# A change to a kernel

A Trainium2 kernel in raw Bass. Each change is traced through the code before it is run; then its result is given, and at the end why.

## The inputs

From the reference program:

~~~python
kernel_name = 'mk_adj_ffn_d1_adj_r2_e5c3f9'
_drawn_inputs = setup_inputs
def setup_inputs(seed: int=0):
    np.random.seed(seed)
    _w = jnp.asarray
    def _rec_inputs():
        import jax
        import jax.numpy as jnp
        _gk = jax.random.key(seed)
        x = -0.0002928 + 1 * jax.random.normal(jax.random.fold_in(_gk, 1), (2048, 512), jnp.float32)
        _w = (1.0 + jnp.arange(2048, dtype=jnp.float32)) ** (-0.5)
        _w = _w / _w.mean()
        _pij = jnp.clip(0.0078125 * _w[:, None] * _w[None, :], 0.0, 1.0)
        _a = jax.random.uniform(jax.random.fold_in(_gk, 2), (2048, 2048)) < _pij
        _af = _a.astype(jnp.float32)
        adj = _af
        return (x, adj)
    x, adj = _rec_inputs()
    def _L0_gnn_setup():
        import jax, jax.numpy as jnp
        import numpy as np
        N = 2048
        D_IN = 512
        H = 16
        DH = D_IN // H
        ALPHA = 0.2
        MASK_VAL = -65500.0
        key = jax.random.key(seed)
        ks = jax.random.split(key, 7)
        x = jax.random.normal(ks[0], (N, D_IN), dtype=jnp.float32)
        adj = jax.random.randint(ks[1], (N, N), 0, 2).astype(jnp.float32)
        s = 1.0 / np.sqrt(D_IN)
        W_seq = jax.random.normal(ks[2], (D_IN, D_IN), dtype=jnp.float32) * s
        a1 = jax.random.normal(ks[3], (DH,), dtype=jnp.float32) / np.sqrt(DH)
        a2 = jax.random.normal(ks[4], (DH,), dtype=jnp.float32) / np.sqrt(DH)
        W_out = jax.random.normal(ks[5], (D_IN, D_IN), dtype=jnp.float32) * s
        b_out = jax.random.normal(ks[6], (D_IN,), dtype=jnp.float32) * 0.01
        return {'x': x, 'adj': adj, 'W_seq': W_seq, 'a1': a1, 'a2': a2, 'W_out': W_out, 'b_out': b_out}
    _L0_gnn_all = _L0_gnn_setup()
    _L0_gnn_in = {k: v for k, v in _L0_gnn_all.items() if k in ('W_seq', 'a1', 'a2', 'W_out', 'b_out')}
    del _L0_gnn_all
    def _L0_ffn_setup():
        import jax, jax.numpy as jnp
        import numpy as np
        NUM_EXPERTS = 8
        CAPACITY_FACTOR = 1.0
        key = jax.random.key(seed)
        k1, k2, k3, k4 = jax.random.split(key, 4)
        B, S, D, E, F = (8, 1024, 512, NUM_EXPERTS, 2048)
        x = jax.random.normal(k1, (B, S, D), dtype=jnp.float32)
        router_w = jax.random.normal(k2, (D, E), dtype=jnp.float32) * D ** (-0.5)
        w1 = jax.random.normal(k3, (E, D, F), dtype=jnp.float32) * D ** (-0.5)
        w2 = jax.random.normal(k4, (E, F, D), dtype=jnp.float32) * F ** (-0.5)
        return {'x': x, 'router_w': router_w, 'w1': w1, 'w2': w2}
    _L0_ffn_all = _L0_ffn_setup()
    _L0_ffn_in = {k: v for k, v in _L0_ffn_all.items() if k in ('router_w', 'w1', 'w2')}
    del _L0_ffn_all
    return {'x': x, 'adj': adj, 'L0_gnn_W_seq': _L0_gnn_in['W_seq'], 'L0_gnn_a1': _L0_gnn_in['a1'], 'L0_gnn_a2': _L0_gnn_in['a2'], 'L0_gnn_W_out': _L0_gnn_in['W_out'], 'L0_gnn_b_out': _L0_gnn_in['b_out'], 'L0_ffn_router_w': _L0_ffn_in['router_w'], 'L0_ffn_w1': _L0_ffn_in['w1'], 'L0_ffn_w2': _L0_ffn_in['w2']}
def setup_inputs(seed=0):
    import zlib
    import numpy as np
    out = dict(_drawn_inputs(seed))
    spreads = {}
    factors = {'L0_gnn_b_out': 4.136}
    for name, (base, spread) in spreads.items():
        noise = np.random.default_rng([zlib.crc32(name.encode()), seed]).standard_normal(out[name].shape)
        drawn = base * np.exp(spread * noise) if base else spread * noise
        out[name] = jnp.asarray(drawn.astype(out[name].dtype))
    for name, factor in factors.items():
        out[name] = (out[name] * factor).astype(out[name].dtype)
    return out
~~~

## The kernel

This version passes the check below. Parts that the changes do not touch are left out, as marked.

~~~python
from contextlib import ExitStack
import concourse.bass as bass
from concourse import mybir
ALU = mybir.AluOpType
ACT = mybir.ActivationFunctionType
AX = mybir.AxisListType
F32 = mybir.dt.float32
BF16 = mybir.dt.bfloat16
F16 = mybir.dt.float16
I32 = mybir.dt.int32
U8 = mybir.dt.uint8
F8 = mybir.dt.float8e4
U32 = mybir.dt.uint32
P = 128
EPS = 1e-5
ALPHA = 0.2
LO = 2048.0
SHIFT = 256.0
STEEP = 2.0 ** 100
EDGE = 112.0
OFF = 4096
DVE_TILES = (2, 5, 7, 10, 12, 15)
def live(t, back, tiles):
    return not isinstance(t, int) or 0 <= t - back < tiles
def wait(eng, sem, count):
    if not isinstance(count, int) or count > 0:
        eng.wait_ge(sem, count)
class Steps:
    def __init__(self, eng, sem):
        self.eng, self.sem, self.base, self.n = eng, sem, 0, 0
    def done(self, ins):
        ins.then_inc(self.sem, 1)
        self.n += 1
        self.eng.wait_ge(self.sem, self.base + self.n)
def in_pairs(eng, tiles, first, last, body, steps=None, per=0):
    for t in range(first):
        body(t, t % 2)
    loops = (tiles - first) // 2
    if steps:
        start, steps.n, before = steps.base, 0, steps.n
        start = start + before
    with eng.Fori(0, loops) as i:
        for k in range(2):
            if steps:
                steps.base, steps.n = start + i * (2 * per) + k * per, 0
            body(i * 2 + (first + k), k)
            assert not steps or steps.n == per, (steps.n, per)
    if steps:
        steps.base, steps.n = start + loops * 2 * per, 0
    for t in range(tiles, last):
        body(t, t % 2)
def gnn_moe(nc, x, adj, W_seq, a1, a2, W_out, b_out, router_w, w1, w2, out):
    N, D = x.shape
    DH = a1.shape[0]
    H = D // DH
    E, _, F = w1.shape
    C = N // E
    T = N // P
    DK = D // P
    FT = F // P
    CT = C // P
    DC = DH + 1
    VC = 2 * DC
    ROW = D + 4
    ACT_TILES = [j for j in range(T) if j not in DVE_TILES]
    NT, NM = 5, 8
    assert len(ACT_TILES) % NT == 0 and T % NM == 0
    s1T_dram = nc.dram_tensor("s1T_dram", (H, N), F32, kind="Internal").ap()
    slots_dram = nc.dram_tensor("slots_dram", (E * C, ROW), F32, kind="Internal").ap()
    with ExitStack() as ctx:
        def sem(name):
            return ctx.enter_context(nc.semaphore(name))
        CONST = 14336
        SIZE = 212608
        arena = ctx.enter_context(nc.sbuf_tensor("arena", [P, SIZE // 4], F32))
        cursor = [0]
        start_of = {}
        def at(offset, name, shape, dt):
            size = {F32: 4, I32: 4, U32: 4, BF16: 2, F16: 2, U8: 1, F8: 1}[dt]
            n = size
            for s in shape[1:]:
                n *= s
            start_of[name] = offset
            cursor[0] = offset + (n + 31) // 32 * 32
            assert cursor[0] <= SIZE, (name, cursor[0])
            return nc.alloc_sbuf_tensor_at(name, shape, dt, offset=ARENA + offset)
        def after(name, shape, dt):
            return at(cursor[0], name, shape, dt)
        ARENA = 16512
# ... lines 90 to 95 left out
        scores = after("scores", [P, T, 2 * H], F32)
        uu = after("uu", [P, H, T, 2], F32)
        uuV = after("uuV", [P, H, T, 2], F32)
        AA = after("AA", [P, H, T, 2], F32)
# ... lines 100 to 128 left out
        seq = after("seq", [P, T, D], F32)
# ... lines 130 to 145 left out
        rows = at(CONST, "rows", [P, T, ROW], F32)
        wout_sb = after("wout_sb", [P, DK, D], F32)
        bout_bc = after("bout_bc", [P, D], F32)
        heads = [after(f"heads{k}", [P, D], F32) for k in range(2)]
        headsT = [after(f"headsT{k}", [P, DK, P], F32) for k in range(2)]
        z = [after(f"z{k}", [P, D], F32) for k in range(2)]
        xn2 = [after(f"xn2_{k}", [P, D], F32) for k in range(2)]
        xn2T = [after(f"xn2T{k}", [P, DK, P], F32) for k in range(2)]
        assert cursor[0] <= start_of["hid"], (cursor[0], start_of["hid"])
        w1_sb = [at(start_of["seq"], "w1_sb0", [P, DK, F], F32)]
        w2_sb = [after("w2_sb0", [P, FT, D], F32)]
        w1_sb.append(at(start_of["wout_sb"], "w1_sb1", [P, DK, F], F32))
        w2_sb.append(after("w2_sb1", [P, FT, D], F32))
        assert cursor[0] <= start_of["tables0"], (cursor[0], start_of["tables0"])
        slot_rows = [at(start_of["tables0"], "slot_rows0", [P, ROW], F32)]
        slot_rows += [after(f"slot_rows{k}", [P, ROW], F32) for k in range(1, 2 * CT)]
        slot_xn = [after(f"slot_xn{k}", [P, D], F32) for k in range(CT)]
        y = [after(f"y{k}", [P, D], F32) for k in range(CT)]
        ez = [after(f"ez{k}", [P, D], F32) for k in range(2)]
        assert cursor[0] <= start_of["seq"], (cursor[0], start_of["seq"])
        xT = [at(CONST, "xT0", [P, DK, C], F32), after("xT1", [P, DK, C], F32)]
        hT = after("hT", [P, FT, C], F32)
        assert cursor[0] <= start_of["wout_sb"]
        rt = [at(start_of["heads0"] + 512 * k, f"rt{k}", [P, T, E], F32) for k in range(8)]
        rt1 = [at(start_of["heads0"] + 4096 + 64 * k, f"rt1_{k}", [P, T], F32) for k in range(6)]
        cum_b = at(start_of["heads0"] + 4608, "cum_b", [P, T, E], BF16)
        oh_b = at(start_of["heads0"] + 4864, "oh_b", [P, T, E], BF16)
        ps = ctx.enter_context(nc.psum_tensor("ps", [P, 8, 512], F32))
        node_ps = ps[:, :, :].rearrange("p b (i c) -> p (b i) c", i=2)
        pool_step, dve_step = sem("pool_step"), sem("dve_step")
        consts = sem("consts")
        wseq_in, a_in, slot_init_out = sem("wseq_in"), sem("a_in"), sem("slot_init_out")
# ... lines 178 to 194 left out
        head_done = sem("head_done")
        post_in, rows_in = sem("post_in"), sem("rows_in")
        heads_ready, heads_turned, headsT_ready = sem("heads_ready"), sem("heads_turned"), sem("headsT_ready")
        proj_product, z_ready, ez_ready = sem("proj_product"), sem("z_ready"), sem("ez_ready")
        xn2_ready, xn2_turned, xn2T_ready = sem("xn2_ready"), sem("xn2_turned"), sem("xn2T_ready")
        logit_product, logits_ready, x1_out = sem("logit_product"), sem("logits_ready"), sem("x1_out")
        top_gap, top_exp, onehot_ready = sem("top_gap"), sem("top_exp"), sem("onehot_ready")
        counts_ready, slots_ready, scattered = sem("counts_ready"), sem("slots_ready"), sem("scattered")
        token_number = sem("token_number")
        waited = sem("waited")
        w_in = [[sem(f"w{m}_in{k}") for k in range(2)] for m in (1, 2)]
        slot_in = [sem(f"slot_in{k}") for k in range(2)]
        sx_ready, sx_turned, xT_ready = sem("sx_ready"), sem("sx_turned"), sem("xT_ready")
        h_product, h_ready, y_product, y_ready = sem("h_product"), sem("h_ready"), sem("y_product"), sem("y_ready")
        y_out = [sem(f"y_out{c}") for c in range(CT)]
        def wait_apart(eng, sem, count):
            wait(eng, sem, count)
            if not isinstance(count, int):
                eng.sem_inc(waited, 1)
        block = ctx.enter_context(nc.Block())
        @block.sync
        def _(sp):
            sp.dma_start(wseq_sb[:], W_seq.rearrange("(k p) n -> p k n", p=P)).then_inc(wseq_in, 16)
            for i, a in enumerate((a1, a2)):
                sp.dma_start(a_bc[:, i, :], a.rearrange("(o d) -> o d", o=1).broadcast_to([P, DH])).then_inc(a_in, 16)
            sp.dma_start(router_sb[:], router_w.rearrange("(k p) e -> p k e", p=P)).then_inc(a_in, 16)
            def load(t, k):
                wait(sp, xn_ready, t - 1)
                sp.dma_start(x_in[k][:], x[bass.ds(t * P, P), :]).then_inc(x_loaded[k], 16)
                wait(sp, deg_ready, t - 1)
                sp.dma_start(adj_in[k][:], adj[bass.ds(t * P, P), :]).then_inc(adj_loaded[k], 16)
            in_pairs(sp, T, 2, T, load)
            sp.wait_ge(consts, 8)
            sp.dma_start(slots_dram.rearrange("(n p) r -> p n r", p=P),
                         slot_init[:].unsqueeze(1).broadcast_to([P, T, ROW])).then_inc(slot_init_out, 16)
            sp.wait_ge(s1T_ready, 4)
            sp.dma_start(s1T_dram, s1T[:]).then_inc(s1T_out, 16)
            sp.wait_ge(s1T_out, 16)
            sp.wait_ge(slot_init_out, 16)
            sp.wait_ge(seq_ready, T)
            def load_a(h, k):
                wait(sp, mask_ready, (h - 1) * T)
                sp.dma_start(a_row[k][:], s1T_dram[bass.ds(h, 1), :].broadcast_to([P, N])).then_inc(a_row_in[k], 16)
            in_pairs(sp, H, 2, H, load_a)
            sp.wait_ge(head_summed, 2 * H)
            for t in range(T):
                sp.dma_start(rows[:, t, 0:D], x[t * P:(t + 1) * P, :]).then_inc(rows_in, 16)
                if t == 0:
                    sp.dma_start(wout_sb[:], W_out.rearrange("(k p) n -> p k n", p=P)).then_inc(post_in, 16)
                    sp.dma_start(bout_bc[:], b_out.rearrange("(o d) -> o d", o=1).broadcast_to([P, D])).then_inc(post_in, 16)
            def load_w(e, k):
                sp.dma_start(w1_sb[k][:], w1[bass.ds(e, 1), :, :].rearrange("o (k p) f -> p (o k) f", p=P)).then_inc(w_in[0][k], 16)
                sp.dma_start(w2_sb[k][:], w2[bass.ds(e, 1), :, :].rearrange("o (k p) d -> p (o k) d", p=P)).then_inc(w_in[1][k], 16)
            load_w(0, 0)
            def store(t, k):
                sp.wait_ge(xn2_ready, t + 1)
                sp.dma_start(out[bass.ds(t * P, P), :], rows[:, bass.ds(t, 1), 0:D].rearrange("p o d -> p (o d)")).then_inc(x1_out, 16)
            in_pairs(sp, T, 2, T, store)
            sp.wait_ge(scattered, 16 * T)
            sp.wait_ge(logits_ready, T)
            load_w(1, 1)
            def load_slots(e, k):
                for c in range(CT):
                    wait(sp, y_out[c], 16 * (e - 1))
                for c in range(CT):
                    sp.dma_start(slot_rows[CT * k + c][:], slots_dram[bass.ds(e * C + c * P, P), :]).then_inc(slot_in[k], 16)
            load_slots(0, 0)
            load_slots(1, 1)
            def refill(e, k):
                load_slots(e, k)
                sp.wait_ge(y_product, CT * (e - 1))
                load_w(e, k)
            in_pairs(sp, E, 2, E, lambda e, k: refill(e, k) if not isinstance(e, int) else None)
            sp.wait_ge(x1_out, 16 * T)
        @block.gpsimd
        def _(pool):
            pool.memset(ident[:], 0.0).then_inc(pool_step, 1)
            pool.memset(ones_b[:], 1.0).then_inc(consts, 1)
            pool.memset(ones[:], 1.0).then_inc(consts, 1)
            pool.memset(slot_init[:], 0.0).then_inc(pool_step, 1)
            pool.wait_ge(pool_step, 2)
            pool.affine_select(out=ident[:], in_=ident[:], compare_op=ALU.not_equal, fill=1.0, base=0,
                               pattern=[[-1, P]], channel_multiplier=1).then_inc(consts, 1)
            pool.memset(slot_init[:].bitcast(I32)[:, D + 1:D + 2], OFF).then_inc(consts, 1)
            pool.wait_ge(consts, 3)
            pool.tensor_copy(ident_b[:], ident[:]).then_inc(consts, 1)
            pool.affine_select(out=earlier_b[:], in_=ones_b[:], compare_op=ALU.is_gt, fill=0.0, base=0,
                               pattern=[[1, P]], channel_multiplier=-1).then_inc(consts, 1)
            pool.iota(first8_i[:], pattern=[[-1, E]], base=E, channel_multiplier=0).then_inc(consts, 1)
            pool.iota(rank8_i[:], pattern=[[C, E]], base=0, channel_multiplier=0).then_inc(consts, 1)
            pool.wait_ge(wseq_in, 16)
            pool.wait_ge(a_in, 48)
            half = H // 2
            for i in range(4):
                if i >= 2:
                    pool.wait_ge(wa_ready, i - 1)
                src = wseq_sb[:, :, (i // 2) * (D // 2):(i // 2 + 1) * (D // 2)]
                for d in range(DK):
                    ins = pool.tensor_tensor(w_times_a[:, i % 2, d, :].rearrange("p (h c) -> p h c", c=DH),
                                             src[:, d, :].rearrange("p (h c) -> p h c", c=DH),
                                             a_bc[:, i % 2, :].unsqueeze(1).broadcast_to([P, half, DH]), ALU.mult)
                ins.then_inc(wa_products, 1)
            pool.wait_ge(rows_in, 16 * T)
            pool.iota(rows[:].bitcast(I32)[:, :, D + 1], pattern=[[P, T]], base=0, channel_multiplier=1).then_inc(token_number, 1)
            pool.wait_ge(token_number, 1)
            pool.wait_ge(slots_ready, 1)
            for t in range(T):
                pool.indirect_dma_start(slots_dram, bass.IndirectOffsetOnAxis(slot_i[:, t:t + 1], 0), rows[:, t, :], None,
                                        bounds_check=E * C - 1, oob_is_err=False).then_inc(scattered, 16)
            pool.wait_ge(x1_out, 16 * T)
            for e in range(E):
                for c in range(CT):
                    n = e * CT + c
                    pool.wait_ge(y_ready, n + 1)
                    pool.indirect_dma_start(out, bass.IndirectOffsetOnAxis(slot_rows[n % (2 * CT)][:].bitcast(U32)[:, D + 1:D + 2], 0),
                                            y[c][:], None, bounds_check=N - 1, oob_is_err=False).then_inc(y_out[c], 16)
            for c in range(CT):
                pool.wait_ge(y_out[c], 16 * E)
        @block.scalar
        def _(act):
# ... lines 315 to 336 left out
            def evacuate_low(h):
                wait(act, head_done, h)
                for half in range(2):
                    act.wait_ge(head_summed, h * 2 + half + 1)
                    s = slice(half * T // 2, (half + 1) * T // 2)
                    act.activation(both[:, s, :], node_ps[:, s, VC:2 * VC], ACT.Copy, scale=1.0 / LO).then_inc(lo_ready, 1)
            def head(h, k):
                for n, j in enumerate(ACT_TILES):
                    if n == 0:
                        act.wait_ge(a_row_in[k], (h // 2 + 1) * 16 if isinstance(h, int) else (h - k) * 8 + 16)
                        act.wait_ge(value_ready, h + 1)
                    wait_apart(act, mask_ready, (h if n >= NT else h - 1) * T + ACT_TILES[n - NT] + 1)
                    act.activation(relus[n % NT][:], a_row[k][:], ACT.Relu, scale=STEEP, bias=steep_now[:, k, j:j + 1],
                                   saturate=False).then_inc(relu_ready, 1)
                    if n == 1 and live(h, 1, H):
                        evacuate_low(h - 1)
# ... lines 353 to 358 left out
            def post(t, k):
                if live(t, 2, T):
                    act.wait_ge(z_ready, t - 1)
                    wait(act, xn2_ready, t - 3)
                    act.activation(ez[k][:], z[k][:], ACT.Exp).then_inc(ez_ready, 1)
                if live(t, 0, T):
                    act.wait_ge(heads_turned, t + 1)
                    wait(act, proj_product, t - 1)
                    act.activation(headsT[k][:].rearrange("p a b -> p (a b)"), ps[:, k, :], ACT.Copy).then_inc(headsT_ready, 1)
                if live(t, 3, T):
                    q = 1 - k
                    act.wait_ge(xn2_turned, t - 2)
                    wait(act, logit_product, t - 4)
                    act.activation(xn2T[q][:].rearrange("p a b -> p (a b)"), ps[:, 4 + q, :], ACT.Copy).then_inc(xn2T_ready, 1)
            in_pairs(act, T, 6, T + 5, post)
            act.wait_ge(var_ready, 2)
            act.activation(newton[1][:], newton[0][:], ACT.Sqrt).then_inc(dev_ready, 1)
            act.wait_ge(top_gap, 1)
            act.activation(rt[1][:], rt[0][:], ACT.Exp).then_inc(top_exp, 1)
            def turn_slots(e, k):
                for c in range(CT):
                    act.wait_ge(sx_turned, e * CT + c + 1)
                    act.activation(xT[k][:, :, c * P:(c + 1) * P],
                                   ps[:, 6 + c, :].rearrange("p (a b) -> p a b", b=P), ACT.Copy).then_inc(xT_ready, 1)
            def expert(e, k, more):
                for g in range(FT // 2):
                    act.wait_ge(h_product, e * (FT // 2) + g + 1)
                    if g == 0:
                        wait(act, y_product, e * CT)
                    act.activation(hT[:, 2 * g:2 * g + 2, :].rearrange("p a b -> p (a b)"), ps[:, g % 4, :],
                                   ACT.Gelu_apprx_tanh).then_inc(h_ready, 1)
                if more:
                    turn_slots(e + 1, 1 - k)
            turn_slots(0, 0)
            expert(0, 0, True)
            expert(1, 1, True)
            with act.Fori(1, E // 2 - 1) as i:
                expert(i * 2, 0, True)
                expert(i * 2 + 1, 1, True)
            expert(E - 2, 0, True)
            expert(E - 1, 1, False)
        @block.vector
        def _(dve):
            steps = Steps(dve, dve_step)
            def copy(dst, src):
                return dve.tensor_scalar(dst, src, 1.0, None, ALU.mult)
            def center(dst, src, k, t, all_stats, ready):
                st = stats[:, k, :]
                steps.done(dve.bn_stats(st, src))
                steps.done(dve.tensor_scalar(mean[:, k:k + 1], st[:, 1:2], st[:, 4:5], 0.5, ALU.add, ALU.mult))
                copy(all_stats[:, bass.ds(t, 1), :].rearrange("p o c -> p (o c)"), st)
                dve.tensor_scalar(dst, src, mean[:, k:k + 1], None, ALU.subtract).then_inc(ready, 1)
            def inverse_deviation(st, nth):
                a, b = newton[0], newton[1]
                steps.done(dve.tensor_tensor(a[:], st[:, :, 2], st[:, :, 5], ALU.add))
                steps.done(dve.tensor_scalar(a[:], a[:], 1.0 / D, EPS, ALU.mult, ALU.add))
                steps.done(dve.tensor_tensor(b[:], st[:, :, 1], st[:, :, 4], ALU.subtract))
                steps.done(dve.tensor_tensor(b[:], b[:], b[:], ALU.mult))
                dve.scalar_tensor_tensor(out=a[:], in0=b[:], scalar=0.25, in1=a[:], op0=ALU.mult, op1=ALU.add).then_inc(var_ready, 1)
                dve.wait_ge(dev_ready, nth)
                steps.done(dve.reciprocal(rstd[:], newton[1][:]))
                steps.done(dve.tensor_tensor(newton[1][:], rstd[:], rstd[:], ALU.mult))
                steps.done(dve.scalar_tensor_tensor(out=newton[1][:], in0=newton[1][:], scalar=-0.5, in1=newton[0][:], op0=ALU.mult, op1=ALU.mult))
                steps.done(dve.scalar_tensor_tensor(out=rstd[:], in0=newton[1][:], scalar=1.5, in1=rstd[:], op0=ALU.add, op1=ALU.mult))
            def sum_w_times_a():
                for i in range(4):
                    dve.wait_ge(wa_products, i + 1)
                    for d in range(DK):
                        ins = dve.tensor_reduce(w_score[:, d, (i % 2) * H + (i // 2) * (H // 2):(i % 2) * H + (i // 2 + 1) * (H // 2)],
                                                w_times_a[:, i % 2, d, :].rearrange("p (h c) -> p h c", c=DH), AX.X, ALU.add)
                    ins.then_inc(wa_ready, 1)
            def prepare(t, k):
                if live(t, 2, T):
                    dve.wait_ge(seq_product, t - 1)
                    copy(seq[:, bass.ds(t - 2, 1), :].rearrange("p o d -> p (o d)"), ps[:, 2 + k, :])
                    copy(scores[:, bass.ds(t - 2, 1), :].rearrange("p o d -> p (o d)"), ps[:, 6, 0:2 * H]).then_inc(seq_ready, 1)
                if live(t, 0, T):
                    dve.wait_ge(x_loaded[k], (t // 2 + 1) * 16 if isinstance(t, int) else (t - k) * 8 + 16)
                    wait(dve, xn_turned, t - 1)
                    center(xn[k][:], x_in[k][:], k, t, tile_stats, xn_ready)
                    dve.wait_ge(deg_ready, t + 1)
# ... lines 440 to 473 left out
            def values(h, k):
                dve.tensor_scalar(steep_now[:, k, :], steep_b[:, bass.ds(h, 1), :].rearrange("p o t -> p (o t)"), 1.0, None, ALU.mult)
                v = value[:].rearrange("p t (b c) -> p t b c", b=2)
                u, uV = (a[:, bass.ds(h, 1), :, :].rearrange("p o t b -> p (o t) b") for a in (uu, uuV))
                dve.tensor_tensor(v[:, :, :, 0:DH], seq[:, :, bass.ds(h * DH, DH)].unsqueeze(2).broadcast_to([P, T, 2, DH]),
                                  uV.unsqueeze(3).broadcast_to([P, T, 2, DH]), ALU.mult)
                dve.tensor_copy(v[:, :, :, DH], u).then_inc(value_ready, 1)
            def split(h, k):
                dve.wait_ge(value_ready, h + 1)
                tb = tables[k]
                steps.done(dve.tensor_scalar(tb[:, :, 0:VC], value[:], 1.0 / LO, None, ALU.mult))
                steps.done(dve.scalar_tensor_tensor(out=tb[:, :, VC:2 * VC], in0=tb[:, :, 0:VC], scalar=-LO, in1=value[:],
                                                    op0=ALU.mult, op1=ALU.add))
                dve.tensor_scalar(tb[:, :, 2 * VC:3 * VC].rearrange("p t (b c) -> p t b c", b=2),
                                  tb[:, :, 0:2 * VC].rearrange("p t (b c) -> p t b c", b=2)[:, :, :, DC:VC],
                                  -1.0, None, ALU.mult).then_inc(table_ready, 1)
            def combine(h):
                for half in range(2):
                    s = slice(half * T // 2, (half + 1) * T // 2)
                    dve.wait_ge(lo_ready, h * 2 + half + 1)
                    ins = dve.tensor_tensor(both[:, s, :], node_ps[:, s, 0:VC], both[:, s, :], ALU.add).then_inc(sums_free, 1)
                dve.wait_ge(sums_free, h * 2 + 4)
                b4 = both[:].rearrange("p t (b c) -> p t b c", b=2)
                A = AA[:, bass.ds(h, 1), :, :].rearrange("p o t b -> p (o t) b").unsqueeze(3).broadcast_to([P, T, 2, DC])
                steps.done(dve.tensor_tensor(b4, b4, A, ALU.mult))
                dve.tensor_tensor(hid[:, :, bass.ds(h, 1), :].rearrange("p t o c -> p t (o c)"), b4[:, :, 0, :], b4[:, :, 1, :],
                                  ALU.add).then_inc(head_done, 1)
# ... lines 501 to 510 left out
                def compare(d):
                    j = DVE_TILES[d]
                    dve.tensor_scalar(above[d % 2][:], a_row[k][:], neg_b[:, bass.ds(h, 1), j:j + 1].rearrange("p o q -> p (o q)"),
                                      EDGE, ALU.is_gt, ALU.mult).then_inc(above_ready, 1)
# ... lines 515 to 553 left out
            def post(t, k):
# ... lines 555 to 567 left out
                if live(t, 3, T):
# ... lines 569 to 574 left out
                    copy(row, ez[q][:])
                    wait(dve, xn2_turned, t - 4)
                    center(xn2[q][:], ez[q][:], q, t - 3, tile_stats, xn2_ready)
            in_pairs(dve, T, 6, T + 5, post, steps, 6)
            dve.wait_ge(logits_ready, T)
            dve.wait_ge(heads_turned, T)
            dve.wait_ge(consts, 8)
# ... lines 582 to 588 left out
            top_all = top[:].unsqueeze(2).broadcast_to([P, T, E])
            dve.tensor_tensor(rt[0][:], logits[:], top_all, ALU.subtract).then_inc(top_gap, 1)
            dve.tensor_copy(first8[:], first8_i[:])
            dve.tensor_copy(rank8[:], rank8_i[:])
# ... lines 593 to 614 left out
            steps.done(dve.tensor_tensor(rt1[4][:], rt1[4][:], rt1[5][:], ALU.add))
            steps.done(dve.tensor_tensor(rt1[4][:], rt1[4][:], rt1[3][:], ALU.add))
            dve.tensor_copy(slot_i[:], rt1[4][:]).then_inc(slots_ready, 1)
            def norm_slots(e, k):
                dve.wait_ge(slot_in[k], (e // 2 + 1) * 16 * CT if isinstance(e, int) else (e - k) * 8 * CT + 16 * CT)
                for c in range(CT):
                    wait(dve, sx_turned, (e - 1) * CT + c + 1)
                    r = slot_rows[CT * k + c]
                    dve.tensor_scalar(slot_xn[c][:], r[:, 0:D], r[:, D + 2:D + 3], r[:, D + 3:D + 4], ALU.subtract, ALU.mult).then_inc(sx_ready, 1)
            def expert(e, k, more):
                if more:
                    norm_slots(e + 1, 1 - k)
                for c in range(CT):
                    dve.wait_ge(y_product, e * CT + c + 1)
                    wait(dve, y_out[c], e * 16)
                    r = slot_rows[CT * k + c]
                    dve.scalar_tensor_tensor(out=y[c][:], in0=ps[:, 4 + c, :], scalar=r[:, D:D + 1], in1=r[:, 0:D],
                                             op0=ALU.mult, op1=ALU.add).then_inc(y_ready, 1)
            norm_slots(0, 0)
            expert(0, 0, True)
            expert(1, 1, True)
            with dve.Fori(1, E // 2 - 1) as i:
                expert(i * 2, 0, True)
                expert(i * 2 + 1, 1, True)
            expert(E - 2, 0, True)
            expert(E - 1, 1, False)
        @block.tensor
        def _(pe):
            pe.wait_ge(consts, 8)
            pe.wait_ge(wseq_in, 16)
            def turn(dst_bank, src, ready):
                for d in range(DK):
                    ins = pe.transpose(ps[:, dst_bank, d * P:(d + 1) * P], src[:, d * P:(d + 1) * P], ident[:])
                ins.then_inc(ready, 1)
            def prepare(t, k):
                if live(t, 1, T):
                    q = 1 - k
                    pe.wait_ge(xnT_ready, t)
                    wait(pe, seq_ready, t - 2)
                    for d in range(DK):
                        pe.matmul(ps[:, 2 + q, :], xnT[q][:, d, :], wseq_sb[:, d, :], start=(d == 0), stop=(d == DK - 1))
                    if isinstance(t, int) and t == 1:
                        pe.wait_ge(wa_ready, 4)
                    wait(pe, seq_ready, t - 1)
                    for d in range(DK):
                        ins = pe.matmul(ps[:, 6, 0:2 * H], xnT[q][:, d, :], w_score[:, d, :], start=(d == 0), stop=(d == DK - 1))
                    ins.then_inc(seq_product, 1)
                if live(t, 0, T):
                    pe.wait_ge(xn_ready, t + 1)
                    wait(pe, xnT_ready, t - 1)
                    turn(k, xn[k], xn_turned)
                    pe.wait_ge(adjb_ready, t + 1)
                    for half, (left, turned) in enumerate(((adjT_half0, adj_turned0), (adjT_half1, adj_turned1))):
                        wait(pe, left, t)
                        bank = ps[:, 4 + half, :].bitcast(BF16)
                        for j in range(T // 2):
                            jt = half * (T // 2) + j
                            ins = pe.transpose(bank[:, j * P:(j + 1) * P], adj_b[k][:, jt * P:(jt + 1) * P], ident_b[:])
                        ins.then_inc(turned, 1)
            in_pairs(pe, T, 2, T + 1, prepare)
            pe.wait_ge(seq_ready, T)
# ... lines 676 to 678 left out
            for g in range(4):
                for t in range(4 * g, 4 * g + 4):
                    ins = pe.transpose(ps[0:H, g, (t % 4) * P:(t % 4 + 1) * P], scores[:, t, 0:H], ident[:])
                ins.then_inc(s1_turned, 1)
            pe.transpose(ps[0:H, 4, 0:P], bmax[:], ident[:]).then_inc(bmax_turned, 1)
            pe.wait_ge(bdiag_ready, 1)
# ... lines 685 to 687 left out
            with pe.Fori(0, H // 2) as i:
                for k in range(2):
# ... lines 690 to 692 left out
                    for j in range(T):
                        wait_apart(pe, mask_ready, h * T + j + 1)
                        for n in range(T):
# ... lines 696 to 700 left out
                            if n == T - 1:
                                ins.then_inc(mask_used, 1)
                            ins = pe.matmul(node_ps[:, n, 0:2 * VC].rearrange("p (b c) -> p b c", b=2)[:, :, DC:VC],
                                            adjT[:, j, cols].bitcast(F8), tb[:, j, 2 * VC:3 * VC].rearrange("p (b c) -> p b c", b=2),
                                            start=False, stop=(j == T - 1), skip_group_check=True)
                            if j == T - 1 and (n + 1) % (T // 2) == 0:
                                ins.then_inc(head_summed, 1)
            pe.wait_ge(post_in, 32)
            pe.wait_ge(sums_free, 2 * H + 2)
            def post(t, k):
                q = 1 - k
                if live(t, 1, T):
                    pe.wait_ge(headsT_ready, t)
                    wait(pe, z_ready, t - 2)
                    for d in range(DK):
                        ins = pe.matmul(ps[:, 2 + q, :], headsT[q][:, d, :], wout_sb[:, d, :], start=(d == 0), stop=(d == DK - 1))
                    ins.then_inc(proj_product, 1)
                if live(t, 4, T):
                    pe.wait_ge(xn2T_ready, t - 3)
                    wait(pe, logits_ready, t - 5)
                    for d in range(DK):
                        ins = pe.matmul(ps[:, 6 + k, 0:E], xn2T[k][:, d, :], router_sb[:, d, :], start=(d == 0), stop=(d == DK - 1))
                    ins.then_inc(logit_product, 1)
                if live(t, 0, T):
                    pe.wait_ge(heads_ready, t + 1)
                    wait(pe, headsT_ready, t - 1)
                    turn(k, heads[k], heads_turned)
                if live(t, 3, T):
                    pe.wait_ge(xn2_ready, t - 2)
                    wait(pe, xn2T_ready, t - 4)
                    turn(4 + q, xn2[q], xn2_turned)
            in_pairs(pe, T, 6, T + 5, post)
            pe.wait_ge(onehot_ready, 1)
            counts = ps[:, 0, 0:T * E]
            pe.matmul(counts, earlier_b[:], oh_b[:].rearrange("p t e -> p (t e)"), start=True, stop=False)
            pe.matmul(counts, ones_b[:], cum_b[:].rearrange("p t e -> p (t e)"), start=False, stop=True).then_inc(counts_ready, 1)
            def turn_slots(e):
                for c in range(CT):
                    pe.wait_ge(sx_ready, e * CT + c + 1)
                    wait(pe, xT_ready, (e - 1) * CT + c + 1)
                    turn(6 + c, slot_xn[c], sx_turned)
            def expert(e, k, more):
                pe.wait_ge(w_in[0][k], (e // 2 + 1) * 16 if isinstance(e, int) else (e - k) * 8 + 16)
                pe.wait_ge(xT_ready, e * CT + CT)
                for g in range(FT // 2):
                    wait(pe, h_ready, e * (FT // 2) + g - 3)
                    for f in range(2 * g, 2 * g + 2):
                        for d in range(DK):
                            ins = pe.matmul(ps[:, g % 4, (f % 2) * C:(f % 2 + 1) * C], w1_sb[k][:, d, f * P:(f + 1) * P], xT[k][:, d, :],
                                            start=(f % 2 == 0 and d == 0), stop=(d == DK - 1), skip_group_check=True)
                    ins.then_inc(h_product, 1)
                if more:
                    turn_slots(e + 1)
                pe.wait_ge(w_in[1][k], (e // 2 + 1) * 16 if isinstance(e, int) else (e - k) * 8 + 16)
                for c in range(CT):
                    wait(pe, y_ready, (e - 1) * CT + c + 1)
                    for f in range(FT):
                        pe.wait_ge(h_ready, e * (FT // 2) + f // 2 + 1)
                        ins = pe.matmul(ps[:, 4 + c, :], hT[:, f, c * P:(c + 1) * P], w2_sb[k][:, f, :], start=(f == 0), stop=(f == FT - 1))
                    ins.then_inc(y_product, 1)
            pe.wait_ge(slots_ready, 1)
            turn_slots(0)
            expert(0, 0, True)
            expert(1, 1, True)
            with pe.Fori(1, E // 2 - 1) as i:
                expert(i * 2, 0, True)
                expert(i * 2 + 1, 1, True)
            expert(E - 2, 0, True)
            expert(E - 1, 1, False)
_INS = ["x", "adj", "L0_gnn_W_seq", "L0_gnn_a1", "L0_gnn_a2", "L0_gnn_W_out", "L0_gnn_b_out",
        "L0_ffn_router_w", "L0_ffn_w1", "L0_ffn_w2"]
def kernel(**inputs):
# ... lines 773 to 778 left out
    for name in _INS:
        a = _np.ascontiguousarray(inputs[name])
        arrays[f"in_{name}_dram"] = a
        args.append(nc.dram_tensor(f"in_{name}_dram", a.shape, _mybir.dt.from_np(a.dtype), kind="ExternalInput").ap())
    out = nc.dram_tensor("out_0_dram", inputs["x"].shape, _mybir.dt.float32, kind="ExternalOutput").ap()
# ... lines 784 to 787 left out
~~~

## The check

Each version is built for the chip and then run in the instruction-level simulator with its race detector on. The run must end, and the outputs must be finite and agree with the reference within bounds. A version can fail by a data race, a semaphore race, a deadlock, NaN or inf, wrong values, a read of memory that it has not written, or a refusal by the build. The simulator fills memory that was never written with NaN and refuses most reads of bytes that still belong to an earlier tile. The race detector takes semaphore waits and drains, with what follows from them, as order. Queue order serves between TensorE's matmuls and transposes, except in the row-tile case below; on another engine it does not order a compute instruction's write after an earlier compute instruction's read, whatever the distance. It also counts as data races, when nothing orders them, two engines on one PSUM bank and 32-partition quadrant, reads included; two matmuls from different row tiles of one tiling mode into one bank and quadrant; and two Pool instructions in which different Q7 cores both read or both write the same 16 partitions, the cores being counted from each operand's start partition. A wait on an engine's compute instruction covers its earlier compute instructions. Most reads of SBUF or PSUM bytes last written under another tensor's name are refused, padding included.

## Change 1, to the kernel above

~~~diff
--- before.py
+++ after.py
@@ -11,6 +11,7 @@
 U8 = mybir.dt.uint8
 F8 = mybir.dt.float8e4
 U32 = mybir.dt.uint32
+F32R = mybir.dt.float32r
 P = 128
 EPS = 1e-5
 ALPHA = 0.2
@@ -59,6 +60,9 @@
     DK = D // P
     FT = F // P
     CT = C // P
+    GP = FT // 2
+    WC = 4
+    FC = FT // WC
     DC = DH + 1
     VC = 2 * DC
     ROW = D + 4
@@ -76,7 +80,7 @@
         cursor = [0]
         start_of = {}
         def at(offset, name, shape, dt):
-            size = {F32: 4, I32: 4, U32: 4, BF16: 2, F16: 2, U8: 1, F8: 1}[dt]
+            size = {F32: 4, F32R: 4, I32: 4, U32: 4, BF16: 2, F16: 2, U8: 1, F8: 1}[dt]
             n = size
             for s in shape[1:]:
                 n *= s
@@ -152,20 +156,22 @@
         xn2 = [after(f"xn2_{k}", [P, D], F32) for k in range(2)]
         xn2T = [after(f"xn2T{k}", [P, DK, P], F32) for k in range(2)]
         assert cursor[0] <= start_of["hid"], (cursor[0], start_of["hid"])
-        w1_sb = [at(start_of["seq"], "w1_sb0", [P, DK, F], F32)]
-        w2_sb = [after("w2_sb0", [P, FT, D], F32)]
-        w1_sb.append(at(start_of["wout_sb"], "w1_sb1", [P, DK, F], F32))
-        w2_sb.append(after("w2_sb1", [P, FT, D], F32))
-        assert cursor[0] <= start_of["tables0"], (cursor[0], start_of["tables0"])
-        slot_rows = [at(start_of["tables0"], "slot_rows0", [P, ROW], F32)]
+        def parts(offset, name, shape):
+            raw = at(offset, f"{name}_raw", shape, F32)
+            lo = at(offset, f"{name}_lo", shape, F32R)
+            return raw, after(f"{name}_hi", shape, F32R), lo
+        W_BASE = SIZE - 2 * WC * 2 * FC * D * 4
+        w2_raw, w2_hi, w2_lo = zip(*(parts(W_BASE + c * 2 * FC * D * 4, f"w2_{c}", [P, FC, D]) for c in range(WC)))
+        w1_raw, w1_hi, w1_lo = zip(*(parts(W_BASE + (WC + c) * 2 * FC * D * 4, f"w1_{c}", [P, DK, F // WC]) for c in range(WC)))
+        xT_hi = [at(CONST, "xT_hi0", [P, DK, C], F32R), after("xT_hi1", [P, DK, C], F32R)]
+        xT_lo = [after(f"xT_lo{k}", [P, DK, C], F32R) for k in range(2)]
+        h_raw, h_hi, h_lo = parts(cursor[0], "h", [P, FT, C])
+        slot_rows = [after("slot_rows0", [P, ROW], F32)]
         slot_rows += [after(f"slot_rows{k}", [P, ROW], F32) for k in range(1, 2 * CT)]
         slot_xn = [after(f"slot_xn{k}", [P, D], F32) for k in range(CT)]
         y = [after(f"y{k}", [P, D], F32) for k in range(CT)]
-        ez = [after(f"ez{k}", [P, D], F32) for k in range(2)]
-        assert cursor[0] <= start_of["seq"], (cursor[0], start_of["seq"])
-        xT = [at(CONST, "xT0", [P, DK, C], F32), after("xT1", [P, DK, C], F32)]
-        hT = after("hT", [P, FT, C], F32)
-        assert cursor[0] <= start_of["wout_sb"]
+        assert cursor[0] <= W_BASE, (cursor[0], W_BASE)
+        ez = [at(start_of["scores"], "ez0", [P, D], F32), at(start_of["uu"], "ez1", [P, D], F32)]
         rt = [at(start_of["heads0"] + 512 * k, f"rt{k}", [P, T, E], F32) for k in range(8)]
         rt1 = [at(start_of["heads0"] + 4096 + 64 * k, f"rt1_{k}", [P, T], F32) for k in range(6)]
         cum_b = at(start_of["heads0"] + 4608, "cum_b", [P, T, E], BF16)
@@ -202,7 +208,9 @@
         counts_ready, slots_ready, scattered = sem("counts_ready"), sem("slots_ready"), sem("scattered")
         token_number = sem("token_number")
         waited = sem("waited")
-        w_in = [[sem(f"w{m}_in{k}") for k in range(2)] for m in (1, 2)]
+        w1_in, w2_in = ([sem(f"w{m}_in{c}") for c in range(WC)] for m in (1, 2))
+        w_hi_ready, w_ready, w2_used = sem("w_hi_ready"), sem("w_ready"), sem("w2_used")
+        xT_hi_ready, h_hi_ready = sem("xT_hi_ready"), sem("h_hi_ready")
         slot_in = [sem(f"slot_in{k}") for k in range(2)]
         sx_ready, sx_turned, xT_ready = sem("sx_ready"), sem("sx_turned"), sem("xT_ready")
         h_product, h_ready, y_product, y_ready = sem("h_product"), sem("h_ready"), sem("y_product"), sem("y_ready")
@@ -242,29 +250,50 @@
                 if t == 0:
                     sp.dma_start(wout_sb[:], W_out.rearrange("(k p) n -> p k n", p=P)).then_inc(post_in, 16)
                     sp.dma_start(bout_bc[:], b_out.rearrange("(o d) -> o d", o=1).broadcast_to([P, D])).then_inc(post_in, 16)
-            def load_w(e, k):
-                sp.dma_start(w1_sb[k][:], w1[bass.ds(e, 1), :, :].rearrange("o (k p) f -> p (o k) f", p=P)).then_inc(w_in[0][k], 16)
-                sp.dma_start(w2_sb[k][:], w2[bass.ds(e, 1), :, :].rearrange("o (k p) d -> p (o k) d", p=P)).then_inc(w_in[1][k], 16)
-            load_w(0, 0)
+            def load_w1(e, c):
+                sp.dma_start(w1_raw[c][:], w1[bass.ds(e, 1), :, c * (F // WC):(c + 1) * (F // WC)]
+                             .rearrange("o (k p) f -> p (o k) f", p=P)).then_inc(w1_in[c], 16)
+            def load_w2(e, c):
+                sp.dma_start(w2_raw[c][:], w2[bass.ds(e, 1), c * FC * P:(c + 1) * FC * P, :]
+                             .rearrange("o (k p) d -> p (o k) d", p=P)).then_inc(w2_in[c], 16)
+            sp.wait_ge(head_done, H)
+            for c in range(WC):
+                load_w1(0, c)
+            for c in range(WC // 2, WC):
+                load_w2(0, c)
             def store(t, k):
                 sp.wait_ge(xn2_ready, t + 1)
                 sp.dma_start(out[bass.ds(t * P, P), :], rows[:, bass.ds(t, 1), 0:D].rearrange("p o d -> p (o d)")).then_inc(x1_out, 16)
             in_pairs(sp, T, 2, T, store)
-            sp.wait_ge(scattered, 16 * T)
-            sp.wait_ge(logits_ready, T)
-            load_w(1, 1)
+            sp.wait_ge(heads_ready, T)
+            for c in range(WC // 2):
+                load_w2(0, c)
             def load_slots(e, k):
                 for c in range(CT):
                     wait(sp, y_out[c], 16 * (e - 1))
                 for c in range(CT):
                     sp.dma_start(slot_rows[CT * k + c][:], slots_dram[bass.ds(e * C + c * P, P), :]).then_inc(slot_in[k], 16)
+            sp.wait_ge(scattered, 16 * T)
             load_slots(0, 0)
             load_slots(1, 1)
-            def refill(e, k):
-                load_slots(e, k)
-                sp.wait_ge(y_product, CT * (e - 1))
-                load_w(e, k)
-            in_pairs(sp, E, 2, E, lambda e, k: refill(e, k) if not isinstance(e, int) else None)
+            def refill(e, k, more=True):
+                for c in range(WC):
+                    sp.wait_ge(h_product, (e - 1) * GP + (c + 1) * (GP // WC))
+                    load_w1(e, c)
+                for c in range(WC):
+                    if c < WC - 1:
+                        sp.wait_ge(w2_used, (e - 1) * (WC - 1) + c + 1)
+                    else:
+                        sp.wait_ge(y_product, e * CT)
+                    load_w2(e, c)
+                if more:
+                    load_slots(e + 1, 1 - k)
+            refill(1, 1)
+            with sp.Fori(1, E // 2 - 1) as i:
+                refill(i * 2, 0)
+                refill(i * 2 + 1, 1)
+            refill(E - 2, 0)
+            refill(E - 1, 1, more=False)
             sp.wait_ge(x1_out, 16 * T)
         @block.gpsimd
         def _(pool):
@@ -378,17 +407,25 @@
             def turn_slots(e, k):
                 for c in range(CT):
                     act.wait_ge(sx_turned, e * CT + c + 1)
-                    act.activation(xT[k][:, :, c * P:(c + 1) * P],
-                                   ps[:, 6 + c, :].rearrange("p (a b) -> p a b", b=P), ACT.Copy).then_inc(xT_ready, 1)
+                    act.activation(xT_hi[k][:, :, c * P:(c + 1) * P],
+                                   ps[:, 6 + c, :].rearrange("p (a b) -> p a b", b=P), ACT.Copy).then_inc(xT_hi_ready, 1)
+            def first_part(hi, raw, loaded, e):
+                act.wait_ge(loaded, e * 16 + 16)
+                act.activation(hi[:], raw[:], ACT.Copy).then_inc(w_hi_ready, 1)
             def expert(e, k, more):
-                for g in range(FT // 2):
-                    act.wait_ge(h_product, e * (FT // 2) + g + 1)
-                    if g == 0:
-                        wait(act, y_product, e * CT)
-                    act.activation(hT[:, 2 * g:2 * g + 2, :].rearrange("p a b -> p (a b)"), ps[:, g % 4, :],
-                                   ACT.Gelu_apprx_tanh).then_inc(h_ready, 1)
+                for g in range(GP):
+                    act.wait_ge(h_product, e * GP + g + 1)
+                    for dst in (h_raw, h_hi):
+                        ins = act.activation(dst[:, 2 * g:2 * g + 2, :].rearrange("p a b -> p (a b)"), ps[:, g % 4, :], ACT.Gelu_apprx_tanh)
+                    ins.then_inc(h_hi_ready, 1)
+                    if g % 2 == 0:
+                        first_part(w2_hi[g // 2], w2_raw[g // 2], w2_in[g // 2], e)
                 if more:
                     turn_slots(e + 1, 1 - k)
+                    for c in range(WC):
+                        first_part(w1_hi[c], w1_raw[c], w1_in[c], e + 1)
+            for c in range(WC):
+                first_part(w1_hi[c], w1_raw[c], w1_in[c], 0)
             turn_slots(0, 0)
             expert(0, 0, True)
             expert(1, 1, True)
@@ -621,16 +658,38 @@
                     wait(dve, sx_turned, (e - 1) * CT + c + 1)
                     r = slot_rows[CT * k + c]
                     dve.tensor_scalar(slot_xn[c][:], r[:, 0:D], r[:, D + 2:D + 3], r[:, D + 3:D + 4], ALU.subtract, ALU.mult).then_inc(sx_ready, 1)
+            def second_part(lo, raw, hi, count):
+                dve.wait_ge(w_hi_ready, count)
+                dve.tensor_tensor(lo[:], raw[:], hi[:].bitcast(F32), ALU.subtract).then_inc(w_ready, 1)
+            def turn_slots(e, k):
+                for c in range(CT):
+                    s = slice(c * P, (c + 1) * P)
+                    dve.wait_ge(xT_hi_ready, e * CT + c + 1)
+                    dve.tensor_tensor(xT_lo[k][:, :, s], ps[:, 6 + c, :].rearrange("p (a b) -> p a b", b=P),
+                                      xT_hi[k][:, :, s].bitcast(F32), ALU.subtract).then_inc(xT_ready, 1)
             def expert(e, k, more):
+                for g in range(GP):
+                    pair = slice(2 * g, 2 * g + 2)
+                    dve.wait_ge(h_hi_ready, e * GP + g + 1)
+                    dve.tensor_tensor(h_lo[:, pair, :], h_raw[:, pair, :], h_hi[:, pair, :].bitcast(F32), ALU.subtract).then_inc(h_ready, 1)
+                    if g % 2 == 0:
+                        second_part(w2_lo[g // 2], w2_raw[g // 2], w2_hi[g // 2], e * 2 * WC + WC + g // 2 + 1)
+                    if g == 3 and more:
+                        norm_slots(e + 1, 1 - k)
                 if more:
-                    norm_slots(e + 1, 1 - k)
+                    turn_slots(e + 1, 1 - k)
+                    for c in range(WC):
+                        second_part(w1_lo[c], w1_raw[c], w1_hi[c], (e + 1) * 2 * WC + c + 1)
                 for c in range(CT):
                     dve.wait_ge(y_product, e * CT + c + 1)
                     wait(dve, y_out[c], e * 16)
                     r = slot_rows[CT * k + c]
                     dve.scalar_tensor_tensor(out=y[c][:], in0=ps[:, 4 + c, :], scalar=r[:, D:D + 1], in1=r[:, 0:D],
                                              op0=ALU.mult, op1=ALU.add).then_inc(y_ready, 1)
+            for c in range(WC):
+                second_part(w1_lo[c], w1_raw[c], w1_hi[c], c + 1)
             norm_slots(0, 0)
+            turn_slots(0, 0)
             expert(0, 0, True)
             expert(1, 1, True)
             with dve.Fori(1, E // 2 - 1) as i:
@@ -740,24 +799,40 @@
                     wait(pe, xT_ready, (e - 1) * CT + c + 1)
                     turn(6 + c, slot_xn[c], sx_turned)
             def expert(e, k, more):
-                pe.wait_ge(w_in[0][k], (e // 2 + 1) * 16 if isinstance(e, int) else (e - k) * 8 + 16)
+                def product(dst, a_hi, a_lo, b_hi, b_lo, first, last):
+                    for n, (a, b) in enumerate(((a_hi, b_hi), (a_hi, b_lo), (a_lo, b_hi))):
+                        ins = pe.matmul(dst, a, b, start=first and n == 0, stop=last and n == 2, skip_group_check=True)
+                    return ins
                 pe.wait_ge(xT_ready, e * CT + CT)
-                for g in range(FT // 2):
-                    wait(pe, h_ready, e * (FT // 2) + g - 3)
+                for g in range(GP):
+                    c = g * WC // GP
+                    if g % (GP // WC) == 0:
+                        pe.wait_ge(w_ready, e * 2 * WC + c + 1)
+                    wait(pe, h_ready, e * GP + g - 3)
                     for f in range(2 * g, 2 * g + 2):
+                        cols = slice((f - c * FC) * P, (f - c * FC + 1) * P)
                         for d in range(DK):
-                            ins = pe.matmul(ps[:, g % 4, (f % 2) * C:(f % 2 + 1) * C], w1_sb[k][:, d, f * P:(f + 1) * P], xT[k][:, d, :],
-                                            start=(f % 2 == 0 and d == 0), stop=(d == DK - 1), skip_group_check=True)
+                            ins = product(ps[:, g % 4, (f % 2) * C:(f % 2 + 1) * C], w1_hi[c][:, d, cols], w1_lo[c][:, d, cols],
+                                          xT_hi[k][:, d, :], xT_lo[k][:, d, :], f % 2 == 0 and d == 0, d == DK - 1)
                     ins.then_inc(h_product, 1)
                 if more:
                     turn_slots(e + 1)
-                pe.wait_ge(w_in[1][k], (e // 2 + 1) * 16 if isinstance(e, int) else (e - k) * 8 + 16)
-                for c in range(CT):
-                    wait(pe, y_ready, (e - 1) * CT + c + 1)
-                    for f in range(FT):
-                        pe.wait_ge(h_ready, e * (FT // 2) + f // 2 + 1)
-                        ins = pe.matmul(ps[:, 4 + c, :], hT[:, f, c * P:(c + 1) * P], w2_sb[k][:, f, :], start=(f == 0), stop=(f == FT - 1))
-                    ins.then_inc(y_product, 1)
+                for f in range(FT):
+                    w = f // FC
+                    if f % FC == 0:
+                        pe.wait_ge(w_ready, e * 2 * WC + WC + w + 1)
+                    if f % 2 == 0:
+                        pe.wait_ge(h_ready, e * GP + f // 2 + 1)
+                    for c in range(CT):
+                        if f == 0:
+                            wait(pe, y_ready, (e - 1) * CT + c + 1)
+                        s = slice(c * P, (c + 1) * P)
+                        ins = product(ps[:, 4 + c, :], h_hi[:, f, s], h_lo[:, f, s], w2_hi[w][:, f % FC, :], w2_lo[w][:, f % FC, :],
+                                      f == 0, f == FT - 1)
+                        if f == FT - 1:
+                            ins.then_inc(y_product, 1)
+                    if f % FC == FC - 1 and f < FT - 1:
+                        ins.then_inc(w2_used, 1)
             pe.wait_ge(slots_ready, 1)
             turn_slots(0)
             expert(0, 0, True)
~~~

### Trace

1. The hunks, in order.
   - `F32R` is added, with its size entry. `GP`=8, `WC`=4, `FC`=4.
   - The weight, xT, h, slot and `ez` buffers are laid out again. Each hi/lo triple has raw and lo on the same bytes.
   - New semaphores are `w1_in[4]`, `w2_in[4]`, `w_hi_ready`, `w_ready`, `w2_used`, `xT_hi_ready`, `h_hi_ready`.
   - SP: chunked weight loads, a new `refill`, and the order of the slot loads.
   - ACT: hi copies of w1, w2, xT and h. The `y_product` wait is gone.
   - DVE: lo = raw - hi for w, xT and h.
   - PE: three products per tile, y interleaved over banks 4 and 5, and `w2_used`.

2. Space. N=2048, E=8, C=256, CT=2, DK=4, FT=16, ROW=516.
   - `W_BASE` = 212608 - 131072 = 81536. A chunk is 16384 bytes: raw/lo 8192, then hi 8192. w2 takes 81536..147072 and w1 takes 147072..212608, exactly `SIZE`.
   - Low side: xT_hi 14336..22528, xT_lo ..30720, h raw/lo ..47104, h hi ..63488. The four slot_rows of 2064 pad to 2080 each, reaching 71808. slot_xn reaches 75904 and y reaches 80000.
   - 80000 <= 81536, so the assert holds.

3. What did those low bytes hold before? rows 14336..47360, wout 55552, bout 57600, heads 61696, headsT 65792, z 69888, xn2 73984, xn2T 78080.
   - rt, rt1, cum_b and oh_b end at 62720, below slot_rows at 63488 and inside h_hi.
   - slot_rows lands on headsT1, z and xn2_0. SP loads it after `scattered, 16 * T`. The scatter waits on `slots_ready`, which DVE raises after `logits_ready, T` and the counts. Every PE, ACT and DVE use of those buffers lies behind that.
   - h_hi is written only after `h_product`, and PE stands behind `slots_ready`.
   - The store DMAs read rows, which xT_hi and h overwrite. The earlier xT0 and hT lay on those bytes too. The one new writer there, DVE on xT_lo, waits for `xT_hi_ready`, so it comes after ACT's own write. Any ordering of the stores before ACT is not traced here.

4. First weight loads. w1 and w2 chunks 2 and 3 (114304 and up) wait for `head_done, H`. DVE's last combine follows ACT's `lo_ready` and PE's `head_summed`, so attention traffic is over.
   - Only hid has to survive. It is 16*16*33*4 = 33792 bytes and starts at 78080 or later. Does it end by 114304? Its line is left out; a start up to 80512 would satisfy that.
   - Chunks 0 and 1, which cover hid's middle, wait for `heads_ready, T`.
   - xn2T ends at 78080, below 81536, so the post phase is not hit.

5. `ez0` on scores and `ez1` on uu: scores is 16*32*4 = 2048 bytes and uu is 16*16*2*4 = 2048, each equal to one [P,512] F32 tile. ACT writes ez after `z_ready`, which comes after every DVE `values`. PE's transposes of scores precede the attention. The bytes are written as ez before they are read as ez. Their offset is declared among lines left out, so overlap with rows cannot be excluded by sum. The four 2048-byte tables take 8192 of the 14336 bytes below CONST, which is plausible.

6. Names with raw/lo aliasing. DMA writes `w1_raw`, ACT reads raw, DVE reads raw and writes `lo` after `w_hi_ready`, PE reads lo, and the next DMA writes raw. No read of raw follows the lo write within one expert. h is the same per pair: ACT writes raw and hi, DVE waits `h_hi_ready`, and PE waits `h_ready`. `hi[:].bitcast(F32)` keeps its own tensor.

7. Counts of `w_hi_ready`. ACT emits w1(0) 1..4, w2(0) 5..8 at g=0,2,4,6, then w1(1) 9..12. DVE waits c+1; then e*8+4+g//2+1, giving 5..8 for e=0; then (e+1)*8+c+1, giving 9..12. For e=3, w2 gives 29..32. The DVE order of `w_ready` is the same, and PE waits e*8+c+1 and e*8+4+w+1. They agree.

8. Reuse of the weight chunks. `refill(1,1)` waits `h_product` 2, 4, 6, 8. Chunk c serves g=2c and 2c+1, with cols from f-4c = 0..3, so PE has finished it. w2 waits `w2_used` 1, 2, 3 and then `y_product` 2. For e=4 it waits 10, 11, 12 and 8. PE raises `w2_used` at f=3, 7, 11 only, three per expert. ACT's overwrite of hi waits for the DMA, and so for PE. Each `w1_in[c]` has a single DMA outstanding, and ACT's wait e*16+16 passes before the next is issued, so no other increment can meet it.

9. Removed `wait(act, y_product, e * CT)`. Can ACT overwrite h while PE still reads it? ACT waits for `h_product` of expert e, whose matmuls come after all y matmuls of expert e-1 on PE. The Trainium skill's PSUM page states that matmuls start and complete in program order, so this closes it.

10. PSUM banks. Bank g%4 is reused after `h_ready` e*8+g-3. For e=1, g=0 that is 5, so g=4 of expert 0 has been read twice by ACT. For the last expert, e=7, g=7 it is 60, which covers g=3. Banks 6 and 7: ACT reads, then DVE reads after `xT_hi_ready`, and PE rewrites after DVE's `xT_ready`. Bank 6 for c=0 and bank 7 for c=1 may overlap in time but differ. Banks 4 and 5 hold one accumulation group each, so interleaving does not clear the other's bits. In bank g%4 only f even, d=0, n=0 has start. The odd half takes other columns, which the skill's PSUM page describes as overwriting where bits are clear.

11. Cycle check. DVE in expert e blocks on w1(e+1) before it serves y(e).
    - That load needs SP past `refill(e)`: `y_product` e*2 and `y_out` 16e, both belonging to expert e-1, and DVE raised that `y_ready` in the previous body. It then needs `h_product` of expert e, which needs only h_ready.
    - Norm at g=3 needs `load_slots(e+1)` at the end of `refill(e)`, again tied to expert e-1. PE's turn of e+1 needs `sx_ready`, given at g=3.
    - SP runs 1, then (2,3), (4,5), 6, 7. Slots load as 0, 1, then 2..7, so `slot_in` counts match. No cycle appears.

12. Operands and values. ACT and DVE write F32R in SBUF. `xT_lo` has one PSUM input. Both operands of every product are F32R, with outputs of 256 or 512 fp32 columns. The two SBUF inputs start at the same partition. hi*hi + hi*lo + lo*hi drops only lo*lo, which is small. Router logits still use F32, so routing is unchanged. The Trainium skill does not state F32R's rounding width.

13. Weighing. The riskiest new access is the early load of w2 chunks 2 and 3 beside a live hid; `sp.wait_ge(head_done, H)` closes everything there except hid's end, which is not printed. Next is the raw/lo alias, closed by `dve.wait_ge(w_hi_ready, count)`. No printed line shows a fault. The forecast is a pass, with the remaining doubt on the unseen offsets.

Verdict before the run: it passes the check (chance of passing: 78 in 100).

### Result

The version passed the check.

## Why change 1 passed

A near version failed with a data race:

~~~text
RaceCondition: Single-core race (core 0)
WRITE(w2_3_raw_149) without proper synchronization with prior op READ(both_89) which is DVE instruction #699, but this WRITE is only synchronized with DVE instructions through #695. The current op is SDMA packets on HWDGE queue of SP (qSPDynamicHW) engines 0,1,2,3,4,5,6,7,8,9,10,11,12,13,14,15 (#77 on engine 0).
Prior Instruction I-2270 : DVE TensorTensor wait:S[dve_step]>=110 out=[dt.float32@hid_85_set+495:[[8448, 128], [528, 16], [1, 33]]] in=[dt.float32@both_89_set:[[1056, 128], [66, 16], [1, 33]], dt.float32@both_89_set+33:[[1056, 128], [66, 16], [1, 33]]] op=AluOpType.add  update:S[head_done]++1
[cut]
~~~

From that version to this one:

~~~diff
--- before.py
+++ after.py
@@ -257,4 +257,5 @@
                 sp.dma_start(w2_raw[c][:], w2[bass.ds(e, 1), c * FC * P:(c + 1) * FC * P, :]
                              .rearrange("o (k p) d -> p (o k) d", p=P)).then_inc(w2_in[c], 16)
+            sp.wait_ge(head_done, H)
             for c in range(WC):
                 load_w1(0, c)
~~~

The tight spot is the first weight loads, which reuse attention memory. `W_BASE` is 81536, so `w2_raw[3]` covers 130688 to 138880. In the near version the loads of w1 and of w2 chunks 2 and 3 stood behind `sp.wait_ge(head_summed, 2 * H)` but had no wait for DVE's last combine. `head_summed` is raised by PE's matmuls. After it, DVE still has to run `combine` for the last head, which adds the two halves of `both` into `hid`.

The message names that pair. The SP DMA writes `w2_3_raw`, and DVE #699 reads `both`, with DVE ordered only through #695. Its output starts at `hid` element 495 = 15*33, head 15, the last one, and the instruction itself updates `head_done`.

The one line that differs, `sp.wait_ge(head_done, H)`, waits for 16 increments, the last of them from that instruction. The check's text says a wait on an engine's compute instruction covers its earlier compute instructions, so all of DVE's combine work is ordered before the loads. `hid` is read later, in the post phase. Chunks 0 and 1 of w2 are therefore held further, behind `sp.wait_ge(heads_ready, T)`.

On a chip. No chip run of this version is shown, and a pass in the simulator leaves that open.

The trace in hindsight. The forecast was right. Step 4 decided it: it tied `head_done, H` to DVE's last combine. It then named only `hid` as the open risk, whereas the near run shows `both` under `w2_3_raw`; the same wait covers it.

Step 3 is false in "The one new writer there, DVE on xT_lo": DVE also writes `h_lo`, 30720 to 47104, inside rows (14336 to 47360). Step 3 is also short in "slot_rows lands on headsT1, z and xn2_0": 63488 also takes the last 256 bytes of headsT0, which ends at 63744.

Step 3 left open the ordering of the stores, and steps 4 and 5 rested on left-out lines: the end of `hid`, the offset of `ez`. The pass settles these for the simulator only. Step 5's "plausible" was a guess. Step 11 is short in "which needs only h_ready": for `h_product` of expert e, PE also waits for `xT_ready` and for `w_ready` of w1(e). DVE raises both before its body for expert e, so the conclusion stands.

To carry over. When DMA loads are moved onto memory of an earlier phase, check that the issuing queue waits for the last reader of each overlaid buffer (here DVE's `head_done`), and not only for the engine that feeds that reader (PE's `head_summed`).
